# A change to a kernel

A Trainium2 kernel in Tile for eight cores. Each change is traced through the code before it is run; then its result is given, and at the end why.

## The inputs

From the reference program:

~~~python
kernel_name = 'mk_prb_d1_jaxref_r8_4b669b'
~~~

The reference program's inputs, by name, type and shape, before any split over the cores:

~~~text
L0_attn_x: bfloat16 [16, 512, 128]
L0_attn_W_qkv: bfloat16 [128, 3072]
L0_attn_b_qkv: bfloat16 [3072]
L0_attn_W_out: bfloat16 [1024, 128]
L0_attn_b_out: bfloat16 [128]
L0_ffn_wqkv: bfloat16 [2, 128, 1536]
L0_ffn_q_scale: bfloat16 [2, 64]
L0_ffn_k_scale: bfloat16 [2, 64]
L0_ffn_wo: bfloat16 [2, 512, 128]
L0_ffn_ln_g: bfloat16 [2, 128]
L0_ffn_ln_b: bfloat16 [2, 128]
L0_ffn_w1: bfloat16 [2, 128, 682]
L0_ffn_b1: bfloat16 [2, 682]
L0_ffn_w2: bfloat16 [2, 341, 128]
L0_ffn_b2: bfloat16 [2, 128]
~~~

## The kernel

This version passes the check below.

~~~python
import numpy as np
import ml_dtypes
import concourse.bass as bass
from concourse import mybir
BF = mybir.dt.bfloat16
F32 = mybir.dt.float32
ACT = mybir.ActivationFunctionType
ALU = mybir.AluOpType
def input_shard_spec():
    return {"L0_attn_x": (("core_a", "core_b", "hbm"), None, None)}
def _tables():
    D, n, win = 64, 512, 64
    half = np.arange(0, D, 2, dtype=np.float64)
    inv = 1.0 / 10000.0 ** (half / D)
    t = np.arange(n, dtype=np.float64)
    fr = t[:, None] * inv[None, :]
    fr = np.concatenate([fr, fr], -1)
    base = (half + 0.4 * D) / (1.4 * D)
    sc = base[None, :] ** ((t - n // 2) / float(win // 2))[:, None]
    sc = np.concatenate([sc, sc], -1)
    sign = np.where(np.arange(D) < D // 2, -1.0, 1.0)[None, :]
    cos, sin = np.cos(fr), np.sin(fr) * sign
    tabs = [cos * sc, sin * sc, cos / sc, sin / sc]
    out = np.stack([np.concatenate([a.T, a.T], 0) for a in tabs], 1)
    return np.ascontiguousarray(out.astype(np.float32)).astype(ml_dtypes.bfloat16)
def _consts():
    ident = np.eye(128)
    cent = np.eye(128) - 1.0 / 128
    mean = np.full((128, 128), 1.0 / 128)
    sel = np.zeros((128, 4, 128))
    for hp in range(4):
        sel[:64, hp, 2 * hp] = 1
        sel[64:, hp, 2 * hp + 1] = 1
    lm = np.zeros((128, 8, 64))
    p, q = np.arange(128)[:, None], np.arange(64)[None, :]
    bad = np.where(p < 64, q > p, q < p - 64)
    lm[:] = np.where(bad, -30000.0, 0.0)[:, None, :]
    lm[:64, 0, :] = -30000.0
    out = np.concatenate([ident, cent, mean, sel.reshape(128, 512), lm.reshape(128, 512)], 1)
    return np.ascontiguousarray(out.astype(np.float32)).astype(ml_dtypes.bfloat16)
def kernel(tc, ins, outs):
    nc = tc.nc
    V, A, G, P, S = nc.vector, nc.scalar, nc.gpsimd, nc.tensor, nc.sync
    x_d = ins["L0_attn_x"]
    out_d = outs[0]
    tab_d = nc.inline_tensor(_tables(), name="rot_tables")
    con_d = nc.inline_tensor(_consts(), name="consts")
    from contextlib import ExitStack
    with ExitStack() as es:
        es.enter_context(nc.allow_non_contiguous_dma("layouts"))
        es.enter_context(nc.allow_low_precision("bf16"))
        cp = es.enter_context(tc.tile_pool(name="const", bufs=1))
        wk = es.enter_context(tc.tile_pool(name="work", bufs=2))
        ps = es.enter_context(tc.tile_pool(name="psum", bufs=1, space=bass.MemoryType.PSUM))
        dp = es.enter_context(tc.tile_pool(name="dram", bufs=1, space=bass.MemoryType.DRAM))
        def ct(shape, name, dt=BF):
            return cp.tile(shape, dt, name=name)
        x_sb = ct([128, 8, 128], "x_sb")
        con = ct([128, 11 * 128], "con")
        ident, cent, meanm = con[:, 0:128], con[:, 128:256], con[:, 256:384]
        sel = con[:, 384:896].rearrange("p (h m) -> p h m", h=4)
        lmask = con[:, 896:1408]
        wf = [ct([128, 1536], f"wqkv{l}") for l in range(2)]
        wqkv = ct([128, 3072], "wqkv_m")
        scr = ct([4, 4, 32], "scr")
        tab = wk.tile([128, 4, 512], BF, name="tab", tag="oT", bufs=2)
        vrow = ct([23, 128], "vrow")
        b1r = ct([2, 682], "b1r")
        wo = [ct([128, 4, 128], f"wo{l}") for l in range(2)]
        w1 = [ct([128, 682], f"w1_{l}") for l in range(2)]
        FB = [(0, 114), (114, 114), (228, 113)]
        w2 = [ct([114, 3, 128], f"w2_{l}") for l in range(2)]
        wout = ct([128, 8, 128], "wout")
        def load_x(b):
            S.dma_start(out=x_sb[:, 4 * b:4 * b + 4, :], in_=x_d[b, :, :].rearrange("(p k) c -> p k c", k=4))
        def load_ffn(l):
            S.dma_start(out=wo[l][:], in_=ins["L0_ffn_wo"][l, :, :].rearrange("(h p) c -> p h c", p=128))
            S.dma_start(out=w1[l][:], in_=ins["L0_ffn_w1"][l, :, :])
            S.dma_start(out=w2[l][:, 0:2, :], in_=ins["L0_ffn_w2"][l, 0:228, :].rearrange("(j p) c -> p j c", p=114))
            S.dma_start(out=w2[l][0:113, 2, :], in_=ins["L0_ffn_w2"][l, 228:341, :])
        G.dma_start(out=vrow[0:8, :], in_=ins["L0_attn_b_qkv"][0:1024].rearrange("(h p) -> h p", p=128))
        G.dma_start(out=vrow[8:16, :], in_=ins["L0_attn_b_qkv"][2048:3072].rearrange("(h p) -> h p", p=128))
        G.dma_start(out=vrow[16:17, :], in_=ins["L0_attn_b_out"][:].rearrange("(o p) -> o p", o=1))
        G.dma_start(out=vrow[17:19, :], in_=ins["L0_ffn_ln_g"][:, :])
        G.dma_start(out=vrow[19:21, :], in_=ins["L0_ffn_ln_b"][:, :])
        G.dma_start(out=vrow[21:23, :], in_=ins["L0_ffn_b2"][:, :])
        load_x(0)
        S.dma_start(out=con[:, 0:128], in_=con_d[:, 0:128])
        load_x(1)
        S.dma_start(out=scr[0:2, 0:2, :], in_=ins["L0_ffn_q_scale"][:, :].rearrange("l (t d) -> l t d", t=2))
        S.dma_start(out=scr[2:4, 0:2, :], in_=ins["L0_ffn_k_scale"][:, :].rearrange("l (t d) -> l t d", t=2))
        S.dma_start(out=wf[0][:], in_=ins["L0_ffn_wqkv"][0, :, :])
        S.dma_start(out=tab[:], in_=tab_d[:, :, :])
        S.dma_start(out=wqkv[:, 0:2048], in_=ins["L0_attn_W_qkv"][:, 0:2048])
        S.dma_start(out=wqkv[:, 2048:], in_=ins["L0_attn_W_qkv"][:, 2048:])
        S.dma_start(out=con[:, 128:], in_=con_d[:, 128:])
        load_ffn(0)
        S.dma_start(out=b1r[:], in_=ins["L0_ffn_b1"][:, :])
        S.dma_start(out=wf[1][:], in_=ins["L0_ffn_wqkv"][1, :, :])
        S.dma_start(out=wout[:], in_=ins["L0_attn_W_out"][:, :].rearrange("(h p) c -> p h c", p=128))
        load_ffn(1)
        eps = ct([128, 1], "eps", F32)
        V.memset(eps[:], 1e-5)
        def prep_scales():
            rep = ct([4, 2, 2, 2, 32], "screp")
            for hf in range(2):
                V.tensor_copy(out=rep[:, 0, hf, :, :], in_=scr[:, 0:2, :])
                V.tensor_copy(out=rep[:, 1, hf, 0, :], in_=scr[:, 1, :])
                V.tensor_copy(out=rep[:, 1, hf, 1, :], in_=scr[:, 0, :])
            sp_ = ps.tile([128, 2, 4], F32, name="scp", tag="m", bufs=4)
            for q in range(2):
                P.matmul(sp_[:, q, :], rep[:, q, :, :, :].rearrange("p h t d -> p (h t d)"), ident[0:4, 0:4],
                         start=True, stop=True)
            V.tensor_copy(out=scf[:], in_=sp_[:])
            prep_tab(0)
        scf = ct([128, 2, 4], "scf", F32)
        def prep_tab(l):
            t = ct([128, 4, 512], f"ltab{l}")
            for i in range(4):
                col = 2 * (i // 2) + l
                V.tensor_scalar(out=t[:, i, :], in0=tab[:, i, :], scalar1=scf[:, i % 2, col:col + 1], scalar2=None, op0=ALU.mult)
            ltab.append(t)
        ltab = []
        wrot = []
        def prep_wrot(l, eng):
            wr = ct([128, 1024], f"wrot{l}")
            sv = wf[l][:, 0:1024].rearrange("p (h t d) -> p h t d", t=2, d=32)
            dv = wr[:, :].rearrange("p (h t d) -> p h t d", t=2, d=32)
            eng.tensor_copy(out=dv[:, :, 0, :], in_=sv[:, :, 1, :])
            eng.tensor_copy(out=dv[:, :, 1, :], in_=sv[:, :, 0, :])
            wrot.append(wr)
        fvec = ct([128, 23], "fvec", F32)
        vecb = ct([128, 23], "vecb")
        obias = ct([128, 1], "obias", F32)
        b1f = [ct([114, 6], f"b1f{l}", F32) for l in range(2)]
        def prep_vecs():
            vp = ps.tile([128, 24], BF, name="vecp", tag="m", bufs=4)
            P.transpose(vp[:, 0:23], vrow[:, :], ident[0:23, 0:23])
            V.tensor_copy(out=fvec[:, :], in_=vp[:, 0:23])
            V.tensor_copy(out=vecb[:], in_=vp[:, 0:23])
        def prep_mlp(l):
            bp1 = ps.tile([114, 6, 2], F32, name="b1p", tag="m", bufs=4)
            for j, (o, n) in enumerate(FB):
                for g in range(2):
                    c = slice(g * 341 + o, g * 341 + o + n)
                    P.matmul(bp1[0:n, 2 * j + g, 0:1], w1[l][:, c], vecb[:, 19 + l:20 + l], start=True, stop=False)
                    P.matmul(bp1[0:n, 2 * j + g, 0:1], b1r[:, c], ident[0:2, l:l + 1], start=False, stop=True)
            V.tensor_copy(out=b1f[l][:, 0:4], in_=bp1[:, 0:4, 0])
            V.tensor_copy(out=b1f[l][0:113, 4:6], in_=bp1[0:113, 4:6, 0])
            V.tensor_scalar(out=w1[l][:], in0=w1[l][:], scalar1=fvec[:, 17 + l:18 + l], scalar2=None, op0=ALU.mult)
        def prep_out():
            bp = ps.tile([128, 1], F32, name="bp", tag="m", bufs=4)
            for hp in range(8):
                P.matmul(bp[:], wout[:, hp, :], vecb[:, 8 + hp:9 + hp], start=(hp == 0), stop=(hp == 7))
            V.tensor_scalar(out=obias[:], in0=bp[:], scalar1=fvec[:, 16:17], scalar2=fvec[:, 22:23], op0=ALU.add, op1=ALU.add)
        xnT = ct([128, 2, 512], "xnT")
        xT = [xnT, ct([128, 2, 512], "xT1", F32)]
        hT = ct([128, 2, 516], "hT")
        st = ct([128, 8, 6], "st", F32)
        mv = ct([128, 8, 2], "mv", F32)
        rs = ct([128, 8], "rs", F32)
        xn = wk.tile([128, 8, 128], BF, name="xn", tag="otm", bufs=2)
        A.preload_act_table_set("natural_log_exp_and_others")
        G.memset(hT[64:128, :, 0:1], 0.0)
        for b in range(2):
            sl = slice(4 * b, 4 * b + 4)
            for k in range(4 * b, 4 * b + 4):
                V.bn_stats(out=st[:, k, :], in_=x_sb[:, k, :])
                V.bn_aggr(out=mv[:, k, :], in_=st[:, k, :])
            A.activation(out=rs[:, sl], in_=mv[:, sl, 1], func=ACT.Ln, bias=eps[:])
            A.activation(out=rs[:, sl], in_=rs[:, sl], func=ACT.Exp, scale=-0.5)
            tp = ps.tile([128, 512], BF, name="tp", tag=f"f{b}", bufs=2)
            for k in range(4 * b, 4 * b + 4):
                V.tensor_scalar(out=xn[:, k, :], in0=x_sb[:, k, :], scalar1=mv[:, k, 0:1], scalar2=rs[:, k:k + 1],
                                op0=ALU.subtract, op1=ALU.mult)
                P.transpose(tp[:, (k % 4) * 128:(k % 4 + 1) * 128], xn[:, k, :], ident)
            tv = tp[:].rearrange("c (k p) -> c p k", k=4)
            V.tensor_copy(out=hT[0:64, b, 0:512].rearrange("c (p k) -> c p k", k=4), in_=tv[0:64])
            V.tensor_copy(out=hT[64:128, b, 1:513].rearrange("c (p k) -> c p k", k=4), in_=tv[64:128])
            A.copy(out=xnT[:, b, :].rearrange("c (p k) -> c p k", k=4), in_=tv)
        prep_scales()
        prep_wrot(0, G)
        prep_vecs()
        va_l = [ct([128, 4, 8, 65], f"va_l{b}") for b in range(2)]
        va_m = [ct([128, 4, 8, 65], f"va_m{i}") for i in range(2)]
        for t in va_l + va_m:
            G.memset(t[:, :, :, 64:65], 1.0)
        va_s = [ct([128, 4, 520], f"va_s{b}") for b in range(2)]
        for t in va_s:
            G.memset(t[0:64, 0, :], 0.0)
        qk = [[ct([128, 576], f"qk{b}_{j}") for j in range(8)] for b in range(2)]
        for b in range(2):
            for j in range(4, 8):
                G.memset(qk[b][j][:, 0:64], 0.0)
        rdr = [[[dp.tile([8, 512], BF, name=f"rdr{l}{b}{g}") for g in range(2)] for b in range(2)] for l in range(2)]
        cnt = [0]
        cur = [0]
        def f_tile(shape, name, dt=F32):
            return ps.tile(shape, dt, name=name, tag=f"f{cur[0]}", bufs=2)
        def m_tile(shape, name, dt=F32):
            return ps.tile(shape, dt, name=name, tag="m", bufs=4)
        def s_tile(name):
            return ps.tile([128, 512], F32, name=name, tag="m", bufs=4)
        nosync = mybir.DependencyInfo(mybir.DependencyClass.NoSync, mybir.DependencyReason.DATA)
        fence = {"since": [], "last": None}
        def actx(*a, **k):
            ins = A.activation(*a, **k).ins
            if fence["last"] is not None:
                tc.add_manual_dep(ins, fence["last"], nosync, reason="act table order")
            fence["since"].append(ins.name)
            return ins
        def gelu_begin():
            fence["block"] = []
        def gelu(**k):
            ins = A.activation(func=ACT.Gelu, **k).ins
            for nm in (fence["since"] if not fence["block"] else fence["block"][-1:]):
                tc.add_manual_dep(ins, nm, nosync, reason="act table order")
            fence["block"].append(ins.name)
        def gelu_end():
            pre = A.preload_act_table_set("natural_log_exp_and_others").ins
            tc.add_manual_dep(pre, fence["block"][-1], nosync, reason="act table order")
            fence["last"] = pre.name
            fence["since"] = []
        hT1 = ct([128, 2, 512], "hT1")
        G.memset(hT1[64:128, :, 0:1], 0.0)
        fin = []
        mine = [ct([128, 512], f"mine{b}") for b in range(2)]
        every = [dp.tile([128, 8, 512], BF, name="every0"), ct([128, 8, 512], "every1")]
        FBN = FB
        def ffn_attn(l, b, hin, xin):
            def rot_tile(j):
                pa = f_tile([128, 512], "pa")
                P.matmul(pa[:], wf[l][:, j * 128:(j + 1) * 128], hin[:, b, 0:512], start=True, stop=True)
                pb = f_tile([128, 512], "pb")
                P.matmul(pb[:], wrot[l][:, j * 128:(j + 1) * 128], hin[:, b, 0:512], start=True, stop=True)
                sq = wk.tile([128, 512], BF, name=f"sq{b}", bufs=5)
                actx(out=sq[:], in_=pa[:], func=ACT.Square)
                ti = 0 if j < 4 else 2
                t1 = wk.tile([128, 512], BF, name="t1", bufs=3)
                t2 = wk.tile([128, 512], BF, name="t2", bufs=3)
                V.tensor_tensor(out=t1[:], in0=pa[:], in1=ltab[l][:, ti, :], op=ALU.mult)
                V.tensor_tensor(out=t2[:], in0=pb[:], in1=ltab[l][:, ti + 1, :], op=ALU.mult)
                t3 = qk[b][j][:, 0:512] if j < 4 else qk[b][j][:, 64:576]
                G.tensor_tensor(out=t3, in0=t1[:], in1=t2[:], op=ALU.add)
                return sq, t3
            def norm_chain(g, sqs):
                ss = f_tile([128, 512], "ss")
                for i in range(4):
                    P.matmul(ss[:], sel[:, i, :], sqs[i][:], start=(i == 0), stop=(i == 3))
                ssc = wk.tile([8, 512], F32, name="ssc", bufs=1)
                V.tensor_scalar(out=ssc[:], in0=ss[0:8, :], scalar1=1e-24, scalar2=None, op0=ALU.max)
                actx(out=ssc[:], in_=ssc[:], func=ACT.Ln)
                rr = wk.tile([8, 512], BF, name="rr", bufs=2)
                actx(out=rr[:], in_=ssc[:], func=ACT.Exp, scale=-0.5)
                dr = rdr[l][b][g]
                S.dma_start(out=dr[:, :], in_=rr[:])
                rb = wk.tile([128, 4, 512], BF, name="rb", bufs=2)
                for hf in range(2):
                    src = dr[:, :].rearrange("(j t) n -> t j n", t=2)[hf:hf + 1, :, :]
                    S.dma_start(out=rb[hf * 64:(hf + 1) * 64, :, :], in_=src.to_broadcast([64, 4, 512]))
                return rb
            def apply_norm(rb, trs):
                for i in range(4):
                    V.tensor_tensor(out=trs[i], in0=trs[i], in1=rb[:, i, :], op=ALU.mult)
            def scores(hp):
                pt = wk.tile([128, 2, 512], BF, name="ptl", tag=f"ptl{b}", bufs=2)
                sp = [f_tile([128, 512], f"sl{i}") for i in range(2)]
                for i in range(2):
                    P.matmul(sp[i][:], ident, lmask, start=True, stop=False)
                for w in range(8):
                    for i in range(2):
                        pr = slice(i * 64, (i + 1) * 64)
                        P.matmul(sp[i][:, w * 64:(w + 1) * 64], qk[b][4 + hp][pr, w * 64:w * 64 + 128],
                                 qk[b][hp][pr, w * 64:(w + 1) * 64], start=False, stop=(w == 7))
                for i in range(2):
                    actx(out=pt[:, i, :], in_=sp[i][:], func=ACT.Exp, scale=8.0)
                return pt[:].rearrange("p i (w q) -> p i w q", q=64)
            def values(hp, pv):
                for i in range(2):
                    h = 2 * hp + i
                    op = f_tile([128, 4, 65], "opl")
                    for m in range(4):
                        vv = va_s[b][:, m, h * 65:(h + 1) * 65]
                        P.matmul(op[0:64, m, :], pv[:, i, 2 * m, :], vv, start=True, stop=True)
                        P.matmul(op[64:128, m, :], pv[:, i, 2 * m + 1, :], va_l[b][:, m, h, :], start=True, stop=True)
                    rl = wk.tile([128, 4], F32, name="rl", bufs=4)
                    V.reciprocal(out=rl[:], in_=op[:, :, 64])
                    V.tensor_tensor(out=otok[:, :, h, :], in0=op[:, :, 0:64],
                                    in1=rl[:].unsqueeze(2).to_broadcast([128, 4, 64]), op=ALU.mult)
            rbs, trs = [], []
            for g in range(2):
                sqs = []
                trs.append([])
                for j in (2 * g, 2 * g + 4, 2 * g + 1, 2 * g + 5):
                    sq, t3 = rot_tile(j)
                    sqs.append(sq)
                    trs[g].append(t3)
                    yield 1.3
                rbs.append(norm_chain(g, sqs))
                if g == 0:
                    for k in range(4):
                        vp = f_tile([128, 512], "vp")
                        P.matmul(vp[:], hin[:, b, k * 128:(k + 1) * 128], wf[l][:, 1024:1536], start=True, stop=True)
                        actx(out=va_l[b][:, k, :, 0:64], in_=vp[:].rearrange("p (h d) -> p h d", d=64), func=ACT.Copy)
                        if k % 2:
                            yield 0.8
                    vflat = va_l[b][:].rearrange("p k h d -> p k (h d)")
                    S.dma_start(out=va_s[b][0:64, 1:4, :], in_=vflat[64:128, 0:3, :])
                    S.dma_start(out=va_s[b][64:128, :, :], in_=vflat[0:64, :, :])
            apply_norm(rbs[0], trs[0])
            yield 1.0
            otok = wk.tile([128, 4, 8, 64], BF, name="otok", bufs=2)
            p0 = scores(0)
            yield 1.2
            p1 = scores(1)
            yield 1.2
            apply_norm(rbs[1], trs[1])
            values(0, p0)
            yield 1.2
            p2 = scores(2)
            yield 1.2
            values(1, p1)
            yield 1.0
            p3 = scores(3)
            yield 1.2
            values(2, p2)
            yield 1.0
            values(3, p3)
            yield 1.0
            oT = wk.tile([128, 4, 512], BF, name="oT", tag="oT", bufs=2)
            for qb in range(0, 4, 2):
                tp = f_tile([128, 4, 2, 128], "tpl", BF)
                for q2 in range(2):
                    for hp in range(4):
                        P.transpose(tp[:, hp, q2, :], otok[:, qb + q2, 2 * hp:2 * hp + 2, :].rearrange("p h d -> p (h d)"), ident)
                V.tensor_copy(out=oT[:, :, qb * 128:(qb + 2) * 128], in_=tp[:].rearrange("p h q t -> p h (q t)"))
            yield 1.5
            wp = f_tile([128, 512], "wp")
            for hp in range(4):
                P.matmul(wp[:], wo[l][:, hp, :], oT[:, hp, :], start=(hp == 0), stop=(hp == 3))
            x1 = wk.tile([128, 512], F32, name="x1", bufs=2)
            V.tensor_tensor(out=x1[:], in0=wp[:], in1=xin[:, b, :], op=ALU.add)
            h2 = wk.tile([128, 512], BF, name="h2", tag="h2", bufs=2)
            G.memset(h2[64:128, 0:1], 0.0)
            V.tensor_copy(out=h2[0:64, :], in_=x1[0:64, :])
            V.tensor_copy(out=h2[64:128, 1:512], in_=x1[64:128, 0:511])
            hc = f_tile([128, 512], "hc")
            P.matmul(hc[:], cent, h2[:], start=True, stop=True)
            sq2 = wk.tile([128, 512], BF, name="sq2", bufs=2)
            actx(out=sq2[:], in_=hc[:], func=ACT.Square)
            vr = f_tile([128, 512], "vr")
            P.matmul(vr[:], meanm, sq2[:], start=True, stop=True)
            lr = wk.tile([128, 512], F32, name="lr", bufs=1)
            actx(out=lr[:], in_=vr[:], func=ACT.Ln, bias=eps[:])
            actx(out=lr[:], in_=lr[:], func=ACT.Exp, scale=-0.5)
            hn = wk.tile([128, 512], BF, name="hn", bufs=2)
            V.tensor_tensor(out=hn[:], in0=hc[:], in1=lr[:], op=ALU.mult)
            state[(l, b)] = (x1, hn)
            yield 4.0
        state = {}
        def mlp_stage(l, b):
            x1, hn = state[(l, b)]
            act = wk.tile([114, 3, 512], BF, name="act", bufs=2)
            for j, (o, n) in enumerate(FB):
                gp = f_tile([128, 512], "gp")
                P.matmul(gp[0:n, :], w1[l][:, 341 + o:341 + o + n], hn[:], start=True, stop=True)
                ge = wk.tile([128, 512], BF, name="ge", bufs=3)
                gelu(out=ge[0:n, :], in_=gp[0:n, :], bias=b1f[l][0:n, 2 * j + 1:2 * j + 2])
                ap_ = f_tile([128, 512], "ap_")
                P.matmul(ap_[0:n, :], w1[l][:, o:o + n], hn[:], start=True, stop=True)
                V.scalar_tensor_tensor(out=act[0:n, j, :], in0=ap_[0:n, :], scalar=b1f[l][0:n, 2 * j:2 * j + 1],
                                       in1=ge[0:n, :], op0=ALU.add, op1=ALU.mult)
            return act
        def mlp_out(l, b, act):
            x1, hn = state[(l, b)]
            if l == 0:
                yp = f_tile([128, 512], "yp")
                for j, (o, n) in enumerate(FB):
                    P.matmul(yp[:], w2[l][0:n, j, :], act[0:n, j, :], start=(j == 0), stop=(j == 2))
                V.scalar_tensor_tensor(out=xT[1][:, b, :], in0=yp[:], scalar=fvec[:, 21:22], in1=x1[:],
                                       op0=ALU.add, op1=ALU.add)
                V.tensor_copy(out=hT1[0:64, b, :], in_=xT[1][0:64, b, :])
                G.tensor_copy(out=hT1[64:128, b, 1:512], in_=xT[1][64:128, b, 0:511])
            else:
                xb = wk.tile([128, 512], BF, name="xb", tag="h2", bufs=2)
                V.tensor_scalar(out=xb[:], in0=x1[:], scalar1=obias[:], scalar2=None, op0=ALU.add)
                fin.append((b, xb, act))
        def finish(b, xb, act):
            cur[0] = b
            yp = f_tile([128, 4, 128], "yfin")
            for k in range(4):
                P.matmul(yp[:, k, :], xb[:, k::4], ident, start=True, stop=False)
                for j, (o, n) in enumerate(FB):
                    P.matmul(yp[:, k, :], act[0:n, j, k::4], w2[1][0:n, j, :], start=False, stop=(j == 2))
            V.tensor_tensor(out=mine[b][:].rearrange("p (k c) -> p k c", k=4), in0=yp[:], in1=ypart[:, 4 * b:4 * b + 4, :], op=ALU.add)
        def lockstep(gens, skew):
            gs = [[skew * b, g, b] for b, g in enumerate(gens)]
            t = 0.0
            while gs:
                e = min(gs, key=lambda e: e[0])
                cur[0] = e[2]
                try:
                    e[0] += next(e[1])
                except StopIteration:
                    gs.remove(e)
                    continue
                nt = min([e[0] for e in gs])
                if nt > t:
                    yield nt - t
                    t = nt
        def ffn_pair(skew0, skew1):
            yield from lockstep([ffn_attn(0, b, hT, xT[0]) for b in range(2)], skew0)
            yield 2.0
            gelu_begin()
            acts = []
            for b in range(2):
                cur[0] = b
                acts.append(mlp_stage(0, b))
            gelu_end()
            for b in range(2):
                cur[0] = b
                mlp_out(0, b, acts[b])
            yield 2.0
            def last(b):
                yield from ffn_attn(1, b, hT1, xT[1])
                gelu_begin()
                act = mlp_stage(1, b)
                gelu_end()
                mlp_out(1, b, act)
                yield 4.0
            yield from lockstep([last(b) for b in range(2)], skew1)
        ypart = ct([128, 8, 128], "ypart", F32)
        SOFF = {0: 0, 1: 512, 3: 896, 2: 1024}
        def mha():
            otms = {}
            def vproj(u):
                b, hh = divmod(u, 2)
                for k in range(4):
                    vp = m_tile([128, 512], "vpm")
                    P.matmul(vp[:], xnT[:, b, k * 128:(k + 1) * 128], wqkv[:, 2048 + hh * 512:2048 + (hh + 1) * 512],
                             start=True, stop=True)
                    actx(out=va_m[u % 2][:, k, :, 0:64], in_=vp[:].rearrange("p (h d) -> p h d", d=64), func=ACT.Copy)
                    if k % 2:
                        yield 1.0
            def proj(n):
                b, hp = divmod(n, 8)
                qp = m_tile([128, 512], "qp")
                P.matmul(qp[:], wqkv[:, hp * 128:(hp + 1) * 128], xnT[:, b, :], start=True, stop=True)
                qs = wk.tile([128, 512], BF, name="qs", bufs=3)
                V.tensor_scalar(out=qs[:], in0=qp[:], scalar1=fvec[:, hp:hp + 1], scalar2=None, op0=ALU.add)
                kp = m_tile([128, 512], "kp")
                P.matmul(kp[:], wqkv[:, 1024 + hp * 128:1024 + (hp + 1) * 128], xnT[:, b, :], start=True, stop=True)
                ks = wk.tile([128, 512], BF, name="ks", bufs=3)
                actx(out=ks[:], in_=kp[:], func=ACT.Copy)
                return qs, ks
            def values(n, pt):
                u = n // 4
                if u not in otms:
                    otms[u] = wk.tile([128, 4, 8, 64], BF, name="otm", tag="otm", bufs=2)
                for i in range(2):
                    h = 2 * (n % 4) + i
                    op = m_tile([128, 4, 65], "opm")
                    for qb in range(4):
                        for kb in range(qb + 1):
                            o = SOFF[kb] + (qb - kb) * 128
                            P.matmul(op[:, qb, :], pt[:, i, o:o + 128], va_m[u % 2][:, kb, h, :], start=(kb == 0), stop=(kb == qb))
                    rl = wk.tile([128, 4], F32, name="rlm", bufs=4)
                    V.reciprocal(out=rl[:], in_=op[:, :, 64])
                    V.tensor_tensor(out=otms[u][:, :, h, :], in0=op[:, :, 0:64],
                                    in1=rl[:].unsqueeze(2).to_broadcast([128, 4, 64]), op=ALU.mult)
            def outproj(u):
                b, hh = divmod(u, 2)
                otm = otms[u]
                oT = wk.tile([128, 4, 512], BF, name="oTm", bufs=1)
                for qb in range(0, 4, 2):
                    tp = m_tile([128, 4, 2, 128], "tpm", BF)
                    for q2 in range(2):
                        for hp in range(4):
                            P.transpose(tp[:, hp, q2, :], otm[:, qb + q2, 2 * hp:2 * hp + 2, :].rearrange("p h d -> p (h d)"), ident)
                    V.tensor_copy(out=oT[:, :, qb * 128:(qb + 2) * 128], in_=tp[:].rearrange("p h q t -> p h (q t)"))
                    yield 0.9
                yp = m_tile([128, 4, 128], "ym")
                for k in range(4):
                    for hp in range(4):
                        P.matmul(yp[:, k, :], oT[:, hp, k::4], wout[:, 4 * hh + hp, :], start=(hp == 0), stop=(hp == 3))
                prev = x_sb[:, 4 * b:4 * b + 4, :] if hh == 0 else ypart[:, 4 * b:4 * b + 4, :]
                V.tensor_tensor(out=ypart[:, 4 * b:4 * b + 4, :], in0=yp[:], in1=prev, op=ALU.add)
                yield 0.5
            qk_next = proj(0)
            yield 0.8
            yield from vproj(0)
            pt_prev = None
            for n in range(16):
                qs, ks = qk_next
                pt = wk.tile([128, 2, 1280], BF, name="ptm", bufs=2)
                for u in range(3):
                    kbs = [(0, 0, 512)] if u == 0 else [(1, 0, 384), (3, 384, 128)] if u == 1 else [(2, 0, 256)]
                    w = 256 if u == 2 else 512
                    sp = [s_tile(f"sm{i}") for i in range(2)]
                    for kb, off, m in kbs:
                        for i in range(2):
                            pr = slice(i * 64, (i + 1) * 64)
                            P.matmul(sp[i][:, off:off + m], ks[pr, kb * 128:(kb + 1) * 128], qs[pr, kb * 128:512],
                                     start=True, stop=True)
                    for i in range(2):
                        actx(out=pt[:, i, u * 512:u * 512 + w], in_=sp[i][:, 0:w], func=ACT.Exp, scale=0.125)
                    for kb, off, m in kbs:
                        dv = pt[:, :, u * 512 + off:u * 512 + off + 128]
                        G.affine_select(out=dv, in_=dv, pattern=[[0, 2], [1, 128]], compare_op=ALU.is_ge,
                                        fill=0.0, base=0, channel_multiplier=-1)
                    if u == 0 and n < 15:
                        qk_next = proj(n + 1)
                    yield 1.1
                if pt_prev is not None:
                    values(n - 1, pt_prev)
                    yield 1.3
                pt_prev = pt
                if n == 0:
                    prep_tab(1)
                    prep_mlp(0)
                    prep_wrot(1, G)
                if n == 2:
                    prep_mlp(1)
                    prep_out()
                if n % 4 == 0 and n:
                    yield from outproj(n // 4 - 1)
                if n % 4 == 2 and n < 14:
                    yield from vproj(n // 4 + 1)
            values(15, pt_prev)
            yield 1.0
            yield from outproj(3)
        def weave(*gens):
            live = [[t0, g, sc, i] for i, (g, t0, sc) in enumerate(gens)]
            while live:
                e = min(live, key=lambda e: e[0])
                cur[0] = e[3]
                try:
                    e[0] += next(e[1]) * e[2]
                except StopIteration:
                    live.remove(e)
        weave((ffn_pair(4.0, 8.0), 0.0, 1.0), (mha(), 0.0, 0.76))
        for a in fin:
            finish(*a)
        with tc.collective(replica_groups=[list(range(8))], shared_outs=[e[:] for e in every], sems=2) as cc:
            for b in range(2):
                cc.remote_dma_broadcast_einops(every[b][:], mine[b][:], remote_sem=cc.sems[b], repeat="R p f -> S p R f")
            for b in range(2):
                cc.wait_inc(cc.sems[b], 16, acquire=[every[b][:]])
                for r4 in range(2):
                    S.dma_start(out=out_d[b + 8 * r4:b + 8 * r4 + 7:2, :, :].rearrange("r (p k) c -> p r (k c)", k=4),
                                in_=every[b][:, 4 * r4:4 * r4 + 4, :])
~~~

## The check

Each version is built for the chip and then run in the instruction-level simulator with its race detector on. The run must end, and the outputs must be finite and agree with the reference within bounds. A version can fail by a data race, a semaphore race, a deadlock, NaN or inf, wrong values, a read of memory that it has not written, or a refusal by the build. The simulator fills memory that was never written with NaN and refuses most reads of bytes that still belong to an earlier tile. Tile gives a tile its slot at its first write; tiles of one tag take their slots in the order in which the code first writes them, while other ready work may be reordered; a deadlock over slots is found when the kernel is built.

## Change 1, to the kernel above

~~~diff
--- before.py
+++ after.py
@@ -50,9 +50,10 @@
         es.enter_context(nc.allow_non_contiguous_dma("layouts"))
         es.enter_context(nc.allow_low_precision("bf16"))
         cp = es.enter_context(tc.tile_pool(name="const", bufs=1))
-        wk = es.enter_context(tc.tile_pool(name="work", bufs=2))
-        ps = es.enter_context(tc.tile_pool(name="psum", bufs=1, space=bass.MemoryType.PSUM))
         dp = es.enter_context(tc.tile_pool(name="dram", bufs=1, space=bass.MemoryType.DRAM))
+        inner = es.enter_context(ExitStack())
+        wk = inner.enter_context(tc.tile_pool(name="work", bufs=2))
+        ps = inner.enter_context(tc.tile_pool(name="psum", bufs=1, space=bass.MemoryType.PSUM))
         def ct(shape, name, dt=BF):
             return cp.tile(shape, dt, name=name)
         x_sb = ct([128, 8, 128], "x_sb")
@@ -224,8 +225,11 @@
         hT1 = ct([128, 2, 512], "hT1")
         G.memset(hT1[64:128, :, 0:1], 0.0)
         fin = []
-        mine = [ct([128, 512], f"mine{b}") for b in range(2)]
-        every = [dp.tile([128, 8, 512], BF, name="every0"), ct([128, 8, 512], "every1")]
+        WID = [512, 514]
+        mine = [ct([128, WID[b]], f"mine{b}") for b in range(2)]
+        every = [dp.tile([128, 8, WID[0]], BF, name="every0"), ct([128, 8, WID[1]], "every1")]
+        recip = ct([128, 256], "recip", F32)
+        exact = [False]
         FBN = FB
         def ffn_attn(l, b, hin, xin):
             def rot_tile(j):
@@ -233,7 +237,7 @@
                 P.matmul(pa[:], wf[l][:, j * 128:(j + 1) * 128], hin[:, b, 0:512], start=True, stop=True)
                 pb = f_tile([128, 512], "pb")
                 P.matmul(pb[:], wrot[l][:, j * 128:(j + 1) * 128], hin[:, b, 0:512], start=True, stop=True)
-                sq = wk.tile([128, 512], BF, name=f"sq{b}", bufs=5)
+                sq = wk.tile([128, 512], BF, name="sq", tag=f"sq{0 if exact[0] else b}", bufs=4)
                 actx(out=sq[:], in_=pa[:], func=ACT.Square)
                 ti = 0 if j < 4 else 2
                 t1 = wk.tile([128, 512], BF, name="t1", bufs=3)
@@ -262,8 +266,38 @@
             def apply_norm(rb, trs):
                 for i in range(4):
                     V.tensor_tensor(out=trs[i], in0=trs[i], in1=rb[:, i, :], op=ALU.mult)
+            def exact_scores(hp):
+                pt = wk.tile([128, 2, 512], BF, name="ptl", bufs=2)
+                for i in range(2):
+                    pr = slice(i * 64, (i + 1) * 64)
+                    for g in range(2):
+                        sp = f_tile([64, 4, 128], "sx")
+                        for w4 in range(4):
+                            w = 4 * g + w4
+                            P.matmul(sp[:, w4, :], qk[b][hp][pr, w * 64:(w + 1) * 64],
+                                     qk[b][4 + hp][pr, w * 64:w * 64 + 128], start=True, stop=True)
+                        sm = wk.tile([64, 4, 128], F32, name="smx", tag="smx", bufs=2)
+                        V.tensor_copy(out=sm[:], in_=sp[:])
+                        G.affine_select(out=sm[:], in_=sm[:], pattern=[[0, 4], [1, 128]], compare_op=ALU.is_ge,
+                                        fill=-1e30, base=0, channel_multiplier=-1)
+                        G.affine_select(out=sm[:], in_=sm[:], pattern=[[0, 4], [-1, 128]], compare_op=ALU.is_ge,
+                                        fill=-1e30, base=64, channel_multiplier=1)
+                        if g == 0:
+                            G.memset(sm[:, 0, 0:64], -1e30)
+                        mx = wk.tile([64, 4], F32, name="mxl", bufs=2)
+                        V.reduce_max(out=mx[:], in_=sm[:], axis=mybir.AxisListType.X)
+                        V.tensor_tensor(out=sm[:], in0=sm[:], in1=mx[:].unsqueeze(2).to_broadcast([64, 4, 128]), op=ALU.subtract)
+                        px = wk.tile([64, 4, 128], BF, name="pxl", tag="pxl", bufs=2)
+                        actx(out=px[:], in_=sm[:], func=ACT.Exp, scale=8.0)
+                        tp = f_tile([128, 4, 64], "tx", BF)
+                        for w4 in range(4):
+                            P.transpose(tp[:, w4, :], px[:, w4, :], ident[0:64, 0:64])
+                        V.tensor_copy(out=pt[:, i, g * 256:(g + 1) * 256].rearrange("p (w q) -> p w q", w=4), in_=tp[:])
+                return pt[:].rearrange("p i (w q) -> p i w q", q=64)
             def scores(hp):
-                pt = wk.tile([128, 2, 512], BF, name="ptl", tag=f"ptl{b}", bufs=2)
+                if exact[0]:
+                    return exact_scores(hp)
+                pt = wk.tile([128, 2, 512], BF, name="ptl", tag=f"ptl{0 if exact[0] else b}", bufs=2)
                 sp = [f_tile([128, 512], f"sl{i}") for i in range(2)]
                 for i in range(2):
                     P.matmul(sp[i][:], ident, lmask, start=True, stop=False)
@@ -283,10 +317,10 @@
                         vv = va_s[b][:, m, h * 65:(h + 1) * 65]
                         P.matmul(op[0:64, m, :], pv[:, i, 2 * m, :], vv, start=True, stop=True)
                         P.matmul(op[64:128, m, :], pv[:, i, 2 * m + 1, :], va_l[b][:, m, h, :], start=True, stop=True)
-                    rl = wk.tile([128, 4], F32, name="rl", bufs=4)
-                    V.reciprocal(out=rl[:], in_=op[:, :, 64])
+                    rl = recip[:, 32 * (2 * l + b) + 4 * h:32 * (2 * l + b) + 4 * h + 4]
+                    V.reciprocal(out=rl, in_=op[:, :, 64])
                     V.tensor_tensor(out=otok[:, :, h, :], in0=op[:, :, 0:64],
-                                    in1=rl[:].unsqueeze(2).to_broadcast([128, 4, 64]), op=ALU.mult)
+                                    in1=rl.unsqueeze(2).to_broadcast([128, 4, 64]), op=ALU.mult)
             rbs, trs = [], []
             for g in range(2):
                 sqs = []
@@ -350,7 +384,7 @@
             actx(out=sq2[:], in_=hc[:], func=ACT.Square)
             vr = f_tile([128, 512], "vr")
             P.matmul(vr[:], meanm, sq2[:], start=True, stop=True)
-            lr = wk.tile([128, 512], F32, name="lr", bufs=1)
+            lr = wk.tile([128, 512], F32, name="lr", tag="lr", bufs=1)
             actx(out=lr[:], in_=vr[:], func=ACT.Ln, bias=eps[:])
             actx(out=lr[:], in_=lr[:], func=ACT.Exp, scale=-0.5)
             hn = wk.tile([128, 512], BF, name="hn", bufs=2)
@@ -392,7 +426,7 @@
                 P.matmul(yp[:, k, :], xb[:, k::4], ident, start=True, stop=False)
                 for j, (o, n) in enumerate(FB):
                     P.matmul(yp[:, k, :], act[0:n, j, k::4], w2[1][0:n, j, :], start=False, stop=(j == 2))
-            V.tensor_tensor(out=mine[b][:].rearrange("p (k c) -> p k c", k=4), in0=yp[:], in1=ypart[:, 4 * b:4 * b + 4, :], op=ALU.add)
+            V.tensor_tensor(out=mine[b][:, 0:512].rearrange("p (k c) -> p k c", k=4), in0=yp[:], in1=ypart[:, 4 * b:4 * b + 4, :], op=ALU.add)
         def lockstep(gens, skew):
             gs = [[skew * b, g, b] for b, g in enumerate(gens)]
             t = 0.0
@@ -464,10 +498,10 @@
                         for kb in range(qb + 1):
                             o = SOFF[kb] + (qb - kb) * 128
                             P.matmul(op[:, qb, :], pt[:, i, o:o + 128], va_m[u % 2][:, kb, h, :], start=(kb == 0), stop=(kb == qb))
-                    rl = wk.tile([128, 4], F32, name="rlm", bufs=4)
-                    V.reciprocal(out=rl[:], in_=op[:, :, 64])
+                    rl = recip[:, 128 + 8 * n + 4 * i:128 + 8 * n + 4 * i + 4]
+                    V.reciprocal(out=rl, in_=op[:, :, 64])
                     V.tensor_tensor(out=otms[u][:, :, h, :], in0=op[:, :, 0:64],
-                                    in1=rl[:].unsqueeze(2).to_broadcast([128, 4, 64]), op=ALU.mult)
+                                    in1=rl.unsqueeze(2).to_broadcast([128, 4, 64]), op=ALU.mult)
             def outproj(u):
                 b, hh = divmod(u, 2)
                 otm = otms[u]
@@ -486,6 +520,28 @@
                 prev = x_sb[:, 4 * b:4 * b + 4, :] if hh == 0 else ypart[:, 4 * b:4 * b + 4, :]
                 V.tensor_tensor(out=ypart[:, 4 * b:4 * b + 4, :], in0=yp[:], in1=prev, op=ALU.add)
                 yield 0.5
+            def exact_probs(qs, ks, pt):
+                for i in range(2):
+                    pr = slice(i * 64, (i + 1) * 64)
+                    for qb in range(4):
+                        w = (qb + 1) * 128
+                        sp = s_tile("sxm")
+                        P.matmul(sp[:, 0:w], qs[pr, qb * 128:w], ks[pr, 0:w], start=True, stop=True)
+                        sm = wk.tile([128, 512], F32, name="smm", tag="smx", bufs=2)
+                        V.tensor_copy(out=sm[:, 0:w], in_=sp[:, 0:w])
+                        G.affine_select(out=sm[:, qb * 128:w], in_=sm[:, qb * 128:w], pattern=[[-1, 128]],
+                                        compare_op=ALU.is_ge, fill=-1e30, base=0, channel_multiplier=1)
+                        mx = wk.tile([128, 1], F32, name="mxm", bufs=2)
+                        V.reduce_max(out=mx[:], in_=sm[:, 0:w], axis=mybir.AxisListType.X)
+                        V.tensor_scalar(out=sm[:, 0:w], in0=sm[:, 0:w], scalar1=mx[:], scalar2=None, op0=ALU.subtract)
+                        px = wk.tile([128, 512], BF, name="pxm", tag="pxl", bufs=2)
+                        actx(out=px[:, 0:w], in_=sm[:, 0:w], func=ACT.Exp, scale=0.125)
+                        tp = m_tile([128, 4, 128], "txm", BF)
+                        for kb in range(qb + 1):
+                            P.transpose(tp[:, kb, :], px[:, kb * 128:(kb + 1) * 128], ident)
+                        for kb in range(qb + 1):
+                            o = SOFF[kb] + (qb - kb) * 128
+                            V.tensor_copy(out=pt[:, i, o:o + 128], in_=tp[:, kb, :])
             qk_next = proj(0)
             yield 0.8
             yield from vproj(0)
@@ -493,7 +549,11 @@
             for n in range(16):
                 qs, ks = qk_next
                 pt = wk.tile([128, 2, 1280], BF, name="ptm", bufs=2)
-                for u in range(3):
+                if exact[0]:
+                    exact_probs(qs, ks, pt)
+                    if n < 15:
+                        qk_next = proj(n + 1)
+                for u in range(0 if exact[0] else 3):
                     kbs = [(0, 0, 512)] if u == 0 else [(1, 0, 384), (3, 384, 128)] if u == 1 else [(2, 0, 256)]
                     w = 256 if u == 2 else 512
                     sp = [s_tile(f"sm{i}") for i in range(2)]
@@ -515,11 +575,11 @@
                     values(n - 1, pt_prev)
                     yield 1.3
                 pt_prev = pt
-                if n == 0:
+                if n == 0 and not exact[0]:
                     prep_tab(1)
                     prep_mlp(0)
                     prep_wrot(1, G)
-                if n == 2:
+                if n == 2 and not exact[0]:
                     prep_mlp(1)
                     prep_out()
                 if n % 4 == 0 and n:
@@ -539,13 +599,44 @@
                 except StopIteration:
                     live.remove(e)
         weave((ffn_pair(4.0, 8.0), 0.0, 1.0), (mha(), 0.0, 0.76))
+        ok = wk.tile([128, 256], F32, name="ok", tag="lr", bufs=1)
+        okc = ct([128, 1], "okc", F32)
+        badb = ct([128, 1], "badb")
+        V.tensor_scalar(out=ok[:], in0=recip[:], scalar1=1e-30, scalar2=None, op0=ALU.is_ge)
+        V.scalar_tensor_tensor(out=ok[:], in0=recip[:], scalar=1e30, in1=ok[:], op0=ALU.is_le, op1=ALU.mult)
+        V.reduce_sum(out=okc[:], in_=ok[:], axis=mybir.AxisListType.X)
+        V.tensor_scalar(out=badb[:], in0=okc[:], scalar1=255.5, scalar2=None, op0=ALU.is_lt)
+        bsum = m_tile([128, 1], "bsum")
+        P.matmul(bsum[:], meanm, badb[:], start=True, stop=True)
+        V.tensor_copy(out=mine[1][:, 512:513], in_=bsum[:])
+        V.memset(mine[1][:, 513:514], 0.0)
         for a in fin:
             finish(*a)
-        with tc.collective(replica_groups=[list(range(8))], shared_outs=[e[:] for e in every], sems=2) as cc:
-            for b in range(2):
-                cc.remote_dma_broadcast_einops(every[b][:], mine[b][:], remote_sem=cc.sems[b], repeat="R p f -> S p R f")
-            for b in range(2):
-                cc.wait_inc(cc.sems[b], 16, acquire=[every[b][:]])
-                for r4 in range(2):
-                    S.dma_start(out=out_d[b + 8 * r4:b + 8 * r4 + 7:2, :, :].rearrange("r (p k) c -> p r (k c)", k=4),
-                                in_=every[b][:, 4 * r4:4 * r4 + 4, :])
+        def exchange():
+            with tc.collective(replica_groups=[list(range(8))], shared_outs=[e[:] for e in every], sems=2) as cc:
+                for b in range(2):
+                    cc.remote_dma_broadcast_einops(every[b][:], mine[b][:], remote_sem=cc.sems[b], repeat="R p f -> S p R f")
+                for b in range(2):
+                    cc.wait_inc(cc.sems[b], 16, acquire=[every[b][:]])
+                    for r4 in range(2):
+                        S.dma_start(out=out_d[b + 8 * r4:b + 8 * r4 + 7:2, :, :].rearrange("r (p k) c -> p r (k c)", k=4),
+                                    in_=every[b][:, 4 * r4:4 * r4 + 4, 0:512])
+        flag = ct([1, 1], "flag", F32)
+        flagi = ct([1, 1], "flagi", mybir.dt.int32)
+        exchange()
+        V.reduce_max(out=flag[:], in_=every[1][0:1, :, 512], axis=mybir.AxisListType.X)
+        V.tensor_scalar(out=flagi[:], in0=flag[:], scalar1=0.0, scalar2=None, op0=ALU.is_gt)
+        inner.close()
+        bad = nc.values_load(flagi[0:1, 0:1], min_val=0, max_val=1)
+        with tc.If(bad > 0):
+            with tc.tile_pool(name="work2", bufs=2) as wk, tc.tile_pool(name="psum2", bufs=1, space=bass.MemoryType.PSUM) as ps:
+                exact[0] = True
+                fence.update(since=[], last=None)
+                del fin[:]
+                for g in (mha(), ffn_pair(1e9, 1e9)):
+                    cur[0] = 1
+                    for _ in g:
+                        pass
+                for a in fin:
+                    finish(*a)
+            exchange()
~~~

### Trace

1. Hunks in order.
- Pools: `dp` opens before `inner`, which holds `wk` and `ps`.
- `mine[1]` becomes [128,514], `every[1]` [128,8,514]; new `recip` [128,256] F32 and flag `exact`.
- `sq`: tags `sq0`/`sq1`, 5 to 4 slots each.
- New `exact_scores` (tags `smx`, `pxl`, `ptl`); `scores` branches to it.
- `rl` and `rlm` become slices of `recip`; `lr` gets tag "lr".
- `finish` writes `mine[b][:, 0:512]`.
- New `exact_probs`, used by `mha` only when `exact[0]` is set.
- Tail: `ok`, `okc`, `badb`, `bsum`, columns 512 and 513 of `mine[1]`, `exchange()`, `flag`, `flagi`, `inner.close()`, and `tc.If` with pools `work2`/`psum2` and a second exchange.

2. Pools. `with tc.tile_pool(name="work2", bufs=2) as wk, ...` rebinds the same local of `kernel` that the nested functions close over, so `f_tile`, `m_tile` and `wk.tile` calls inside the If use the new pools. Is an old-pool tile touched after `inner.close()`? `fin` is emptied by `del fin[:]`, `state` is rewritten for each (l,b) before being read, and `otms` is local to a new `mha()`. `flagi`, read by `values_load`, is a const tile. `tab` is read only by `prep_tab`, skipped when exact. No old tile is reached.

3. Four `sq` slots. Each group makes four squares, then `norm_chain` reads `sqs[0..3]`. For g=0, squares 0..3 fill the slots and the four `ss` matmuls read them. Square 4 waits for matmul 0. Can that matmul wait on square 4? It needs one `f` slot, freed by the reads of an earlier `pa`/`pb`, all of earlier tiles. No cycle arises; the same holds for g=1 and layer 1.

4. `recip` coverage. Local index is `32*(2*l+b)+4*h`: first 0..3; a middle case l=1,b=0,h=3 gives 76..79; last l=1,b=1,h=7 gives 124..127. Global is `128+8*n+4*i`: n=0 gives 128..135, n=7,i=1 gives 188..191, n=15,i=1 gives 252..255. All 256 columns are written once by VectorE before `ok` is computed, and no two heads share bytes. The check therefore reads no unwritten column. Each `reciprocal` and the multiply reading it form a tracked read-after-write through Tile's semaphores.

5. Flag arithmetic. `ok` is 1 where recip >= 1e-30, multiplied by (recip <= 1e30). For ordinary softmax sums `okc` is 256.0, `is_lt` 255.5 gives 0, and `bsum` is 0. A denominator holds an unmasked diagonal term, so only extreme logits would trip it. `ok` shares tag "lr" with one slot: [128,256] F32 fits 2 KiB. Its first write is after the last `lr`, whose final reader is the `hn` multiply, and nothing before that depends on `ok`.

6. `bsum` is an `m` tile, 4 B per partition in one bank: lhsT `meanm` [128,128], rhs `badb` [128,1], both bf16. The output is the partition mean, equal on all rows. VectorE copies it into column 512, and `memset` covers 513; `finish(1)` covers 0..511. All 514 columns are written before the broadcast.

7. Exchange. `every[1]` rows are 8*514*2 = 8224 B against 8192. The broadcast's source p,f = 128,514 matches `every[1]` [128,8,514]. Output DMAs take `0:512`: for b=1 [128,4,512] against `p r (k c)` of 512. `reduce_max` reads `every[1][0:1, :, 512]`, [1,8] bf16, one slot per sender, into [1,1]. Is it ordered after remote writes? `cc.wait_inc(cc.sems[b], 16, acquire=[every[b][:]])` names those bytes, and Tile tracks the later read. The wait count still has one broadcast per buffer. Internals of the collective are not printed.

8. `flagi` is int32, 0 or 1, matching `min_val=0, max_val=1`. Every core reads the maximum over the same eight flags, so all take the same branch and no core waits for an absent peer. With ordinary data the block is skipped.

9. Does a repeated broadcast overwrite `every` while a peer still reads it? It is a separate `tc.collective` with the same `shared_outs`; collectives have ready signals that peers wait for. The branch also requires a tripped flag.

10. Slots in the If, since a slot deadlock is found at build. `ffn_pair(1e9, 1e9)` makes `lockstep` run b=0 to its end before b=1. Shared `ptl` has two slots: p0, p1, values(0), p2, values(1), p3; each reuse follows its reader. Shared `sq0` is used serially. In `exact_scores`, `sx` then `tx` alternate in two `f` slots and each is copied out. In `exact_probs`, `sxm` and `txm` are likewise drained; pt(n+1) follows values(n-1). PSUM tags f0, f1, m take 2+2+4 = 8 banks. Manual edges restart with `fence.update(since=[], last=None)`, so no edge crosses the If.

11. Operands. `sx` [64,4,128] F32 is 2048 B, one bank; K=64, M=64, N=128. Transposes [64,128] to [128,64] use `ident[0:64,0:64]`. `affine_select` and G memsets act on SBUF `sm`, so GpSimd never touches PSUM. The predicates k-q>=0 and 64-k+q>=0 equal the `lmask` window. `exact_probs` writes pt at the same `SOFF[kb]+(qb-kb)*128` that `values` reads, 0 to 1279.

12. Persistent state for the rerun: `va` ones columns, `qk` zero heads and `hT1` column 0 are not overwritten. `prep_mlp` is skipped, so `w1` is not scaled twice. `ypart` restarts from `x_sb` when hh is 0.

13. Space. Const grows by 4+32+1024 B plus four small tiles. The work pool loses two 1024 B `sq` slots and the eight small `rl`/`rlm` slots, so the first pass shrinks. `work2` adds `smx` 4096 and `pxl` 2048 plus tiny maxima, but drops four `sq` slots (4096) and two `ptl` slots (4096). It is no larger.

14. Weighing. No printed line gives a fault. The riskiest new access is the VectorE read of column 512 of `every[1]`, closed by the `acquire` on `every[b][:]` together with the two column writes into `mine[1]`. What remains open is how the builder treats a collective inside `tc.If` and a 514-wide broadcast; neither is printed. The expectation is a pass.

Verdict before the run: it passes the check (chance of passing: 73 in 100).

### Result

The version passed the check.

## Why change 1 passed

A near version deadlocked:

~~~text
concourse.bass_interp.DeadlockException: Deadlock detected!
Core 0, ins I-3106, BassTilePoolBoundary (release boundary of pool work) from kernel.py::629 deadlocked waiting for instruction I-3303, InstTensorScalarPtr from kernel.py::122 to complete in instruction I-3106
Core 0, ins I-3106, BassTilePoolBoundary (release boundary of pool work) from kernel.py::629 deadlocked waiting for instruction I-3304, InstTensorScalarPtr from kernel.py::122 to complete in instruction I-3106
Core 0, ins I-3121, BassTileConditionalBlock from kernel.py::631 deadlocked waiting for instruction I-3106, BassTilePoolBoundary (release boundary of pool work) from kernel.py::629 to complete in instruction I-3121
[cut]
~~~

From that version to this one:

~~~diff
--- before.py
+++ after.py
@@ -576,9 +576,9 @@
                     yield 1.3
                 pt_prev = pt
-                if n == 0:
+                if n == 0 and not exact[0]:
                     prep_tab(1)
                     prep_mlp(0)
                     prep_wrot(1, G)
-                if n == 2:
+                if n == 2 and not exact[0]:
                     prep_mlp(1)
                     prep_out()
@@ -634,5 +634,5 @@
                 fence.update(since=[], last=None)
                 del fin[:]
-                for g in (mha(), ffn_pair(0.0, 1e9)):
+                for g in (mha(), ffn_pair(1e9, 1e9)):
                     cur[0] = 1
                     for _ in g:
~~~

The easiest place to break is the first-pass pool `work`. `inner.close()` releases it before `tc.If(bad > 0)`, yet the arm runs `mha()` again. At n=0 that generator calls `prep_tab(1)`, whose `V.tensor_scalar` reads `tab`, a tile of `work`. `if n == 0 and not exact[0]:` skips the call, because `exact[0] = True` precedes the second `mha()`.

The near version lacked that guard. Its message says the release boundary of pool work waited for I-3303 and I-3304, both InstTensorScalarPtr, while I-3121, the conditional block, waited for that boundary. Both come from kernel.py::122, which by count is the `V.tensor_scalar` line of `prep_tab`; among the calls the guard skips, only `prep_tab(1)` touches a tile of `work`. The release needs the read, the read is inside the block, and the block needs the release. The rule comes from the message: the boundary waits for the instructions it names.

By the code, the second edit matters too. With `ffn_pair(0.0, 1e9)` and tag `sq0` for both batches, four slots would hold two squares of each batch. The fifth write would need the first square's reader, the first `ss` matmul of `norm_chain`, whose `f0` slot comes after the `pa` and `pb` tiles of that batch's third and fourth squares, and those two waiting squares keep both `f0` slots held by their `pa` tiles. `ffn_pair(1e9, 1e9)` runs batch 0 to its end first. The printed part of the message does not show this second cycle: not run alone.

On a chip. No chip run of this version is shown, and a pass in the simulator leaves that open.

The trace in hindsight. Step 2 decided it: "`tab` is read only by `prep_tab`, skipped when exact" closes the near version's fault, and step 10 closes the `sq0` interleaving with the 1e9 skew. Step 14 named column 512 of `every[1]` as the riskiest access, while the near run shows that `tab` after `inner.close()` was the more fragile place. Step 9 leaned on collective internals that are not printed. The pass settles that the builder takes a collective inside `tc.If` and a 514-wide broadcast. Whether the exact arm's values are right stays open if the flag stays 0, as step 8 expects; nothing printed shows the arm executed.

To carry over. When a pool is closed before a conditional block that reruns a generator, list every tile of that pool the rerun could still read, setup helpers included, and check that the rerun reaches none of them: by a guard, as for `tab` here, or by emptying or rewriting what holds the tile, as for `fin` and `state`. If the rerun merges tags, check that its order keeps the first reader within the slot count.
